# A change to a kernel

A Trainium2 kernel in raw Bass. Each change is traced through the code before it is run; then its result is given, and at the end why.

## The inputs

From the reference program:

~~~python
kernel_name = 'mk_gnn_preln_d4_gnn_r16_dd00a3'
~~~

The reference program's inputs, by name, type and shape:

~~~text
x: float32 [3125, 160]
src: int32 [100000]
dst: int32 [100000]
edge_attr_16: float32 [100000, 16]
edge_attr_3: float32 [100000, 3]
edge_attr_4: float32 [100000, 4]
edge_attr_64: float32 [100000, 64]
edge_attr_8: float32 [100000, 8]
node_vec1: float32 [3125, 1]
L0_gnn_W_skip0: float32 [64, 96]
L0_gnn_W_skip1: float32 [32, 32]
L0_gnn_W_nl0: float32 [64, 64]
L0_gnn_W_nl1: float32 [32, 32]
L0_gnn_W_fc1: float32 [64, 64]
L0_gnn_W_fc2: float32 [64, 224]
L0_gnn_W_out_s: float32 [96, 96]
L0_gnn_W_out_v: float32 [128, 32]
L1_gnn_W_sc_s: float32 [64, 64]
L1_gnn_W_sc_v: float32 [32, 32]
L1_gnn_W1_s: float32 [64, 64]
L1_gnn_W1_v: float32 [32, 32]
L1_gnn_W2_s: float32 [96, 64]
L1_gnn_W2_v: float32 [96, 32]
L1_gnn_W3: float32 [96, 1]
L1_gnn_fcW1: float32 [8, 64]
L1_gnn_fcW2: float32 [64, 192]
L2_gnn_Wfc1: float32 [16, 64]
L2_gnn_Wfc2: float32 [64, 192]
L2_gnn_Wsc0: float32 [64, 64]
L2_gnn_Wsc1: float32 [32, 32]
L2_gnn_Wl1_0: float32 [64, 64]
L2_gnn_Wl1_1: float32 [32, 32]
L2_gnn_Wl2_s: float32 [96, 64]
L2_gnn_Wl2_v: float32 [96, 32]
L2_gnn_Wa: float32 [96, 1]
L3_gnn_gamma_s: float32 [64]
L3_gnn_beta_s: float32 [64]
L3_gnn_gamma_v: float32 [32]
L3_gnn_Ws_src: float32 [64, 64]
L3_gnn_Wv_src: float32 [32, 32]
L3_gnn_Ws_dst: float32 [64, 64]
L3_gnn_Wv_dst: float32 [32, 32]
L3_gnn_W_rbf: float32 [16, 224]
L3_gnn_W_alpha: float32 [96, 64]
L3_gnn_alpha_dot: float32 [1, 4, 16]
L3_gnn_Ws_val: float32 [96, 64]
L3_gnn_Wv_val: float32 [128, 32]
L3_gnn_Wg: float32 [64, 32]
L3_gnn_w2_ss: float32 [64]
L3_gnn_w2_sv: float32 [64]
L3_gnn_w2_vs: float32 [32]
L3_gnn_w2_vv0: float32 [32]
L3_gnn_w2_vv1: float32 [32]
L3_gnn_Ws_vlin: float32 [96, 64]
L3_gnn_Wv_vlin: float32 [128, 32]
L3_gnn_Wps: float32 [64, 64]
L3_gnn_Wpv: float32 [32, 32]
~~~

## The kernel

This version passes the check below. Parts that the changes do not touch are left out, as marked.

~~~python
import itertools
import math
from contextlib import ExitStack
import concourse.bass as bass
from concourse import mybir
ALU = mybir.AluOpType
ACT = mybir.ActivationFunctionType
AX = mybir.AxisListType.X
F32 = mybir.dt.float32
I32 = mybir.dt.int32
I16 = mybir.dt.int16
P = 128
NODES, DIM = 3125, 160
SLOTS = 25
# ... lines 15 to 23 left out
HALF = 13
HALVES = ((0, HALF), (HALF, SLOTS))
# ... lines 26 to 29 left out
S, V = 64, 32
# ... lines 31 to 60 left out
def unrolled(count, stages):
    ahead, behind = min(lag for lag, _ in stages), max(lag for lag, _ in stages)
    for i in range(ahead, count + behind):
        for lag, stage in stages:
            if 0 <= i - lag < count:
                stage(i - lag)
def among_first(g, n):
    return isinstance(g, int) and g < n
def build(nc, a, out, layers=(0, 1, 2, 3)):
    with ExitStack() as ctx:
# ... lines 71 to 104 left out
        def carve():
            at = [0]
            def get(*dims, dt=F32):
                n = math.prod(dims)
# ... lines 109 to 112 left out
                v = v[:, 0:math.prod(dims)]
# ... lines 114 to 121 left out
        bank = ctx.enter_context(nc.psum_tensor("bank", [P, 8, 512], F32))
# ... lines 123 to 161 left out
        one = {n: sem(n) for n in (
            "blocks_zeroed", "weights_ready", "gate_weights_mm", "weights_whole",
            "keys_narrowed", "root_asked", "root_done", "table_in",
            "norm_ends", "normed", "h_ready", "h_turned", "h_in_sbuf", "h_mm", "h_out", "table_done", "sum_ready", "x_ready",
# ... lines 166 to 168 left out
            "scalars_in0", "scalars_in1", "hidden_mm", "hidden_out", "weights_mm", "rows_out", "messages_done",
            "sums_mm", "sums_added", "acc_zeroed", "acc_whole", "acc_turned", "acc_in_sbuf", "acc_mm", "acc_out",
# ... lines 171 to 187 left out
        def edge_views():
# ... lines 189 to 196 left out
            v.turned = g(2, GROUP, P)
# ... lines 198 to 222 left out
        def node_views():
# ... lines 224 to 228 left out
            v.small = g(8, SLOTS)
# ... lines 230 to 235 left out
        Nv = node_views()
        def l3_views():
# ... lines 238 to 252 left out
            v.turns = g(2, GROUP, 9)
# ... lines 254 to 326 left out
        def _(sp):
            n = 0
            def load(dst, src):
                nonlocal n
                sp.dma_start(dst, src).then_inc(loaded, 16)
# ... lines 332 to 334 left out
            load(src_i[:, 0:TILES], a["src"])
# ... lines 336 to 354 left out
            def table_out(l):
                tables = ((node_table[l], fore[:, 0:SLOTS * DIM].rearrange("p (j c) -> p j c", j=SLOTS)),) if l < 3 else \
                    ((src_table, fore[:, 0:SLOTS * DIM].rearrange("p (j c) -> p j c", j=SLOTS)), (dst_table, skip[:, :, 0:DIM]))
                for j0, j1 in HALVES:
                    sp.wait_ge(s.h_out, l * SLOTS + j1)
                    for table, rows in tables:
                        sp.dma_start(table.rearrange("(j p) c -> p j c", p=P)[:, j0:j1, :], rows[:, j0:j1, :]).then_inc(s.table_done, 16)
# ... lines 362 to 407 left out
            def sums_in(j):
                if j >= DEPTH:
                    sp.wait_ge(s.sum_ready, j - DEPTH + 1)
                for c in range(CHAINS):
                    sp.dma_start(Nv.car[:, j % DEPTH, c * 480:(c + 1) * 480],
                                 src_sum[c][j * P:(j + 1) * P, :]).then_inc(carried[j % DEPTH], 16)
            barrier(sp, "sp")
            unrolled(ALL_GROUPS, [(-2, edge_keys), (0, edge_scalars)])
            barrier(sp, "sp")
            unrolled(SLOTS, [(0, sums_in)])
            for l in (1, 2):
                table_out(l)
                barrier(sp, "sp")
                unrolled(ALL_GROUPS, [(0, scalars(l))])
                barrier(sp, "sp")
            if 3 in layers:
# ... lines 424 to 436 left out
                unrolled(GROUPS, [(0, rbf), (5, keep_h)])
# ... lines 438 to 459 left out
                unrolled(ALL_GROUPS, [(0, load_h)])
# ... lines 461 to 463 left out
            sp.dma_start(out[0:HALF * P].rearrange("(j p) c -> p j c", p=P), x[:, 0:HALF, :]).then_inc(moved, 16)
            sp.wait_ge(s.x_ready, 2)
            sp.dma_start(out[HALF * P:whole * P].rearrange("(j p) c -> p j c", p=P), x[:, HALF:whole, :]).then_inc(moved, 16)
# ... lines 467 to 470 left out
        def _(pool):
# ... lines 472 to 512 left out
            unrolled(ALL_GROUPS, [(0, scatter)])
            barrier(pool, "pool")
            for l in (1, 2):
# ... lines 516 to 518 left out
                unrolled(ALL_GROUPS, [(0, gathers_by_src(l))])
                barrier(pool, "pool")
            if 3 in layers:
# ... lines 522 to 532 left out
                unrolled(GROUPS, [(0, gather_both)])
# ... lines 534 to 546 left out
        def _(act):
            own = Steps()
            def wload(dst, src):
                act.dma_start(dst, src).then_inc(weights_in, 16)
# ... lines 551 to 601 left out
            asked = {"roots": 0, "functions": 0}
            def root(t, v):
                asked["roots"] += 1
                act.wait_ge(s.root_asked, asked["roots"])
                act.activation(t, v, ACT.Sqrt).then_inc(s.root_done, 1)
            def function(t, v, of, by=1.0):
                asked["functions"] += 1
                act.wait_ge(s.function_asked, asked["functions"])
                act.activation(t, v, of, scale=by).then_inc(s.function_done, 1)
            root(U.j, U.n2)
            barrier(act, "act")
            def roots(l, j0, j1):
                for row in (0,) if l < 3 else (0, 2, 4):
                    root(stats[:, 8, j0:j1], stats[:, row, j0:j1])
            def features(l):
                at = l * SLOTS
                def stage(j):
                    b = j % 4
                    act.wait_ge(s.normed, 2 * l + (1 if j < HALF else 2))
                    if j >= 4:
                        act.wait_ge(s.h_turned, at + j - 3)
                    if l < 3:
                        act.activation(Nv.h[:, b, 0:S], x[:, j, 0:S], ACT.Relu, bias=stats[:, 1, j:j + 1], scale=stats[:, 0, j:j + 1])
                        act.activation(Nv.h[:, b, S:DIM].rearrange("p (i m) -> p m i", i=3),
                                       x[:, j, S:DIM].rearrange("p (m i) -> p m i", i=3), ACT.Relu,
                                       bias=stats[:, 1, j:j + 1], scale=stats[:, 0, j:j + 1]).then_inc(s.h_ready, 1)
                    else:
                        act.activation(Nv.h[:, b, :], fore[:, j * DIM:(j + 1) * DIM], ACT.Copy).then_inc(s.h_ready, 1)
                return stage
            def features_turned(l):
                at = l * SLOTS
                def stage(j):
                    turn, _, buffer, deep = prep_places(l, j)
                    act.wait_ge(s.h_turned, at + j + 1)
                    if j >= deep:
                        act.wait_ge(s.h_mm, at + j - deep + 1)
                    scalars, vectors = bank[0:64, turn, 0:128], bank[0:96, turn, 128:256]
                    if l < 3:
                        act.activation(Nv.hT[0:64, buffer, 0, :], scalars, ACT.Copy)
                        act.activation(Nv.hT[0:96, buffer, 1, :], vectors, ACT.Copy).then_inc(s.h_in_sbuf, 1)
                    else:
                        act.activation(Nv.hT[0:64, buffer, 0, :], scalars, ACT.Identity, bias=beta_s[:], scale=gamma_s[:])
# ... lines 644 to 652 stand in the diff
                if g >= 2:
                    act.wait_ge(s.fc_mm, 2 * g - 2)
                act.activation(E.hid[0:64, b, :], bank[0:64, 0, :], ACT.Relu).then_inc(s.hid_out, 1)
            def fc_out(g):
                b = g % 2
                if g >= 2:
                    act.wait_ge(s.edges_done, g - 1)
                for i in range(2):
                    act.wait_ge(s.fc_mm, 2 * g + i + 1)
                    act.activation(E.w[:, b, 2 * i:2 * i + 2, :].rearrange("p t c -> p (t c)"), bank[:, 1, 0:448], ACT.Copy).then_inc(s.fc_out, 1)
            def run_out(g):
                b, f = g % 2, SPEC[0]["f"]
                for t in range(GROUP):
                    n = g * GROUP + t
                    if g >= 2:
                        act.wait_ge(put[t], (g - 1) * 16)
                    act.wait_ge(s.run_mm, n + 1)
                    act.activation(E.run[:, b, t * f:(t + 1) * f], bank[:, 6 + n % 2, 0:f], ACT.Copy).then_inc(s.run_out, 1)
            def hidden_out(l):
                at = (l - 1) * ALL_GROUPS
                def stage(g):
# ... lines 674 to 680 left out
            def rows_by_y0(l):
                at = (l - 1) * ALL_GROUPS
                def stage(g):
# ... lines 684 to 690 left out
                    last.then_inc(s.rows_out, 1)
                return stage
            def sums_turned(l):
                at = l * SLOTS
                vec, top = SPEC[l]["vec"], 64 if l == 3 else 96
                def stage(j):
                    turn, _, buffer, deep = post_places(l, j)
                    act.wait_ge(s.acc_turned, at + j + 1)
                    if j >= deep:
                        act.wait_ge(s.acc_mm, at + j - deep + 1)
                    act.activation(Nv.hT[0:top, buffer, 0, :], bank[0:top, turn, 0:128], ACT.Copy)
                    act.activation(Nv.hT[0:vec, buffer, 1:4, :], bank[0:vec, turn, 128:512].rearrange("p (i n) -> p i n", i=3),
                                   ACT.Copy).then_inc(s.acc_in_sbuf, 1)
                return stage
            def sums_out(l):
                conv = conv_view(l)
                def stage(j):
                    place = post_places(l, j)[1]
                    act.wait_ge(s.acc_mm, l * SLOTS + j + 1)
                    by = {1: attr, 2: rcnt}[l][:, j:j + 1] if l in (1, 2) else 1.0
                    act.activation(conv[:, j, :], bank[:, place, 0:OUT_WIDTH[l]], ACT.Copy, scale=by).then_inc(s.acc_out, 1)
                return stage
            def post_windows(l):
                unrolled(SLOTS, [(0, sums_turned(l)), (2, sums_out(l))])
            def after_first():
                turned, out = sums_turned(0), sums_out(0)
                ready, ready_turned = features(1), features_turned(1)
                for j in range(HALF):
                    turned(j)
                    out(j)
                function(skip[:, 0:HALF, 0:96], conv_view(0)[:, 0:HALF, 0:96], ACT.Sigmoid)
                roots(1, 0, HALF)
                ready(0)
                for i in range(SLOTS - HALF):
                    turned(HALF + i)
                    ready(i + 1)
                    ready_turned(i)
                    out(HALF + i)
                ready_turned(HALF - 1)
                function(skip[:, HALF:SLOTS, 0:96], conv_view(0)[:, HALF:SLOTS, 0:96], ACT.Sigmoid)
                roots(1, HALF, SLOTS)
                ready(HALF)
                for j in range(HALF, SLOTS):
                    if j + 1 < SLOTS:
# ... lines 735 to 746 stand in the diff
                act.wait_ge(put[t], ALL_GROUPS * 16)
            barrier(act, "act")
            after_first()
            for l in (1, 2):
                barrier(act, "act")
                unrolled(ALL_GROUPS, [(-1, rows_by_y0(l)), (-3, hidden_out(l))])
                barrier(act, "act")
                if l == 1:
                    after_second()
            if 3 in layers:
                post_windows(2)
                prep(3)
                barrier(act, "act")
                def m1_turned(h):
                    act.wait_ge(s.m1_turned, h + 1)
                    act.activation(T.t1[:, h % 2], bank[:, 1:3, 0:384], ACT.Copy).then_inc(s.m1_in_sbuf, 1)
                def weights_by_y0_3(h):
                    b, at = h // 2 % 2, h % 2 * 2
                    act.wait_ge(s.w3_mm, h + 1)
                    for t in range(2):
                        act.activation(T.w[:, b, at + t, 0:96], bank[:, 0, t * 256:t * 256 + 96], ACT.Copy,
# ... lines 768 to 792 left out
                unrolled(TILES // 2, [(-3, m1_turned), (1, linear_out), (-3, values_out), (0, m2_turned),
# ... lines 794 to 824 left out
                unrolled(ALL_GROUPS, [(-1, spread), (0, places)])
# ... lines 826 to 828 left out
                post_windows(3)
                barrier(act, "act")
        @block.tensor
        def _(pe):
# ... lines 833 to 836 left out
            def features_turns(l):
                def stage(j):
                    turn, _, _, deep = prep_places(l, j)
                    pe.wait_ge(s.h_ready, l * SLOTS + j + 1)
                    if j >= deep:
                        pe.wait_ge(s.h_in_sbuf, l * SLOTS + j - deep + 1)
                    for i, (c0, w) in enumerate([(0, 64), (64, 96)]):
                        last = nc.tensor.transpose(bank[0:w, turn, i * P:(i + 1) * P], Nv.h[:, j % 4, c0:c0 + w], ident[:])
                    last.then_inc(s.h_turned, 1)
                return stage
            def features_products(l):
                def stage(j):
                    _, place, buffer, deep = prep_places(l, j)
                    pe.wait_ge(s.h_in_sbuf, l * SLOTS + j + 1)
                    if j >= deep:
                        pe.wait_ge(s.h_out, l * SLOTS + j - deep + 1)
                    o = bank[:, place, :]
                    if l == 0:
                        to_s, to_v = o[:, 0:160], o[:, 160:352]
                    else:
                        both = o[:, 0:320].rearrange("p (a c) -> p a c", a=2)
                        to_s, to_v = both[:, :, 0:S], both[:, :, S:DIM]
                    nc.tensor.matmul(to_s, Nv.hT[0:64, buffer, 0, :], wt[f"in_s{l}"][:], start=True, stop=True)
                    nc.tensor.matmul(to_v, Nv.hT[0:96, buffer, 1, :], wt[f"in_v{l}"][:], start=True, stop=True).then_inc(s.h_mm, 1)
                return stage
            warmed = itertools.count(1)
            def products_on_x(count):
                for _ in range(count):
                    nc.tensor.matmul(bank[:, OUT_BANKS[3], 0:480], ident[:], x[:, 0:3, :].rearrange("p j c -> p (j c)"),
                                     start=True, stop=True)
            def warm():
# ... lines 868 to 875 stand in the diff
                if g:
                    pe.wait_ge(s.hid_out, g)
                nc.tensor.matmul(bank[0:64, 0, :], wt["fc1_0"][:], E.attr[0:64, b, :], start=True, stop=True).then_inc(s.hid_mm, 1)
            def edge_weights(i):
                def stage(g):
                    b = g % 2
                    pe.wait_ge(s.hid_out, g + 1)
                    if g or i:
                        pe.wait_ge(s.fc_out, 2 * g + i)
                    for t in range(2):
                        at = (2 * i + t) * P
                        last = nc.tensor.matmul(bank[:, 1, t * 224:(t + 1) * 224], E.hid[0:64, b, at:at + P], wt["fc2_0"][:],
                                                start=True, stop=True)
                    last.then_inc(s.fc_mm, 1)
                return stage
            table = fore[:, 0:SLOTS * DIM].rearrange("p (j c) -> p j c", c=DIM)
            held = [pe.alloc_register(f"pe_held{i}") for i in range(16)]
            def window_rows(u):
                if u >= UNITS:
                    return table[:, u - UNITS + 1, :]
                if u % 16 == 0:
# ... lines 897 to 900 left out
            def rows_by_dst(g):
# ... lines 902 to 905 left out
                for i in range(2):
                    rows = window_rows(2 * g + i)
                    for t in (2 * i, 2 * i + 1):
                        last = nc.tensor.matmul(rows_mm(b)[:, t, 0:DIM], E.turned[:, b, t, :], rows, start=True, stop=True)
# ... lines 910 to 957 left out
            def sums_turns(l):
                vec = SPEC[l]["vec"]
                top = 64 if l == 3 else 96
                def stage(j):
                    turn, _, _, deep = post_places(l, j)
                    if l == 0:
                        pe.wait_ge(s.sum_ready, j + 1)
                        rows = Nv.sum[:, j % 2, :]
# ... lines 966 to 974 left out
            def sums_products(l):
                vec, out_s = SPEC[l]["vec"], SPEC[l]["out_s"]
                top = 64 if l == 3 else 96
                def stage(j):
                    _, place, buffer, deep = post_places(l, j)
                    pe.wait_ge(s.acc_in_sbuf, l * SLOTS + j + 1)
                    if j >= deep:
                        pe.wait_ge(s.acc_out, l * SLOTS + j - deep + 1)
                    o = bank[:, place, :]
                    last = nc.tensor.matmul(o[:, 0:out_s], Nv.hT[0:top, buffer, 0, :], wt[f"out_s{l}"][:], start=True, stop=True)
                    for i in range(3):
                        last = nc.tensor.matmul(o[:, out_s + V * i:out_s + V * (i + 1)], Nv.hT[0:vec, buffer, 1 + i, :], wt[f"out_v{l}"][:],
                                                start=True, stop=True)
                    if l in (1, 2):
                        last = nc.tensor.matmul(o[:, 160:161], Nv.hT[0:96, buffer, 0, :], wt[f"out_a{l}"][:], start=True, stop=True)
                    last.then_inc(s.acc_mm, 1)
                return stage
            def post_windows(l):
                unrolled(SLOTS, [(0, sums_turns(l)), (2, sums_products(l))])
            def after_first():
                turns, products = sums_turns(0), sums_products(0)
                ready, ready_products = features_turns(1), features_products(1)
                for j in range(HALF):
                    turns(j)
                    products(j)
                for i in range(SLOTS - HALF):
                    turns(HALF + i)
                    ready(i)
                    products(HALF + i)
                    ready_products(i)
                ready(HALF - 1)
                ready_products(HALF - 1)
                pe.wait_ge(s.h_out, SLOTS + HALF)
                warm()
# ... lines 1009 to 1015 stand in the diff
            after_first()
            for l in (1, 2):
                barrier(pe, "pe")
                unrolled(ALL_GROUPS, [(0, sums_by_window(l)), (-2, weights_by_hidden(l)), (-3, hidden_by_scalars(l))])
                barrier(pe, "pe")
                post_windows(l)
                if l == 1:
                    prep(2)
            if 3 in layers:
                prep(3)
                barrier(pe, "pe")
                def edge_w3(h):
                    g, b, at = h // 2, h // 2 % 2, h % 2 * 2
                    if at == 0:
                        pe.wait_ge(s.rbf_in1 if b else s.rbf_in0, 16 * (g // 2 + 1))
                    if h:
                        pe.wait_ge(s.w3_out, h)
                    for t in range(2):
                        last = nc.tensor.matmul(bank[:, 0, t * 256:t * 256 + 224], T.rb[0:16, b, (at + t) * P:(at + t + 1) * P],
                                                wt["rbf"][:], start=True, stop=True)
                    last.then_inc(s.w3_mm, 1)
# ... lines 1037 to 1072 left out
                unrolled(TILES // 2, [(-3, turn_m1), (1, linear), (-3, values), (0, turn_m2), (-6, edge_w3)])
# ... lines 1074 to 1121 left out
                unrolled(ALL_GROUPS, [(0, attended)])
                barrier(pe, "pe")
                products_on_x(WARM)
                post_windows(3)
                barrier(pe, "pe")
        @block.vector
        def _(dve):
# ... lines 1129 to 1137 left out
            asked = {"roots": 0, "functions": 0}
# ... lines 1139 to 1143 left out
            def inverse_root(v, width, eps, t, r):
                V_.tensor_scalar(v, v, 1.0 / width, eps, ALU.mult, ALU.add).then_inc(dve_own, c.step())
                asked_of_act(s.root_asked, s.root_done, "roots")
# ... lines 1147 to 1248 left out
                    scale(f"{w}{l}", down)
                scale(f"out_a{l}", down * (0.1 if l == 1 else 1.0))
            scale("rbf", r3, 160, 192)
            scale("rbf", r2, 192, 224)
            for at, rows, col, by in ((64, 32, 0, r3), (96, 32, 1, r2), (32, 32, 2, r2), (96, 32, 2, r2)):
                V_.tensor_scalar(w2[at:at + rows, col:col + 1], w2[at:at + rows, col:col + 1], by, None, ALU.mult).then_inc(dve_own, c.step())
                dve.wait_ge(dve_own, c.n)
            tt(U.j[0:96, 0:64], wt["val_s"][:, 96:160], alpha_dot[0:96], ALU.mult).then_inc(dve_own, c.step())
            dve.wait_ge(dve_own, c.n)
            V_.tensor_reduce(wt["val_s"][:, 160:164], U.j[0:96, 0:64].rearrange("p (h c) -> p h c", h=4), AX, ALU.add).then_inc(dve_own, c.step())
            dve.wait_ge(dve_own, c.n)
            scale("val_s", 0.2, 160, 164)
            V_.tensor_scalar(alpha_dot[:], alpha_dot[:], 0.8, None, ALU.mult).then_inc(dve_own, c.step())
            dve.wait_ge(dve_own, c.n)
            V_.tensor_scalar(wt["lin_s"][:], wt["lin_s"][:], w2[0:96, 0:1], None, ALU.mult).then_inc(dve_own, c.step())
            dve.wait_ge(dve_own, c.n)
            V_.tensor_scalar(wt["lin_x"][:], wt["lin_x"][:], w2[:, 1:2], None, ALU.mult).then_inc(dve_own, c.step())
            dve.wait_ge(dve_own, c.n)
            V_.tensor_scalar(wt["lin_yz"][:], wt["lin_yz"][:], w2[:, 2:3], None, ALU.mult).then_inc(dve_own, c.step())
            dve.wait_ge(dve_own, c.n)
            dve.wait_ge(dve_own, c.n)
# ... lines 1270 to 1294 stand in the diff
                dve.wait_ge(dve_own, c.n)
                if l == 3:
                    tt(hs, xs, bc(scale0, 2, DIM), ALU.mult).then_inc(dve_own, c.step())
                    dve.wait_ge(dve_own, c.n)
                    tt(hs, hs, bc(shift0, 2, DIM), ALU.add).then_inc(dve_own, c.step())
                    dve.wait_ge(dve_own, c.n)
# ... lines 1301 to 1306 stand in the diff
                    mean_var(hs[:, :, 0:S], S, 3, 2, 1e-5, ns, j0, j1)
                    tt(ns, hs[:, :, 0:S], bc(stats[:, 3, j0:j1], 2, S), ALU.subtract).then_inc(dve_own, c.step())
                    dve.wait_ge(dve_own, c.n)
# ... lines 1310 to 1317 stand in the diff
                    dve.wait_ge(dve_own, c.n)
                    inverse_root(stats[:, 4, j0:j1], V, 1e-5, stats[:, 8, j0:j1], stats[:, 9, j0:j1])
                    for i in range(3):
                        tt(nv[:, :, V * i:V * (i + 1)], hv[:, :, i:3 * V:3], bc(stats[:, 4, j0:j1], 2, V), ALU.mult).then_inc(dve_own, c.step())
                        dve.wait_ge(dve_own, c.n)
                dve.wait_ge(dve_own, c.n)
                dve.sem_inc(s.normed, 1)
            def rows_out(l):
                def stage(j):
                    dve.wait_ge(s.h_mm, l * SLOTS + j + 1)
                    o = bank[:, prep_places(l, j)[1], :]
                    row = fore[:, j * DIM:(j + 1) * DIM]
                    if l == 0:
                        V_.tensor_copy(row[:, 0:S], o[:, 0:64])
                        V_.tensor_copy(row[:, S:DIM], o[:, 160:256])
                        V_.tensor_copy(skip[:, j, 0:96], o[:, 64:160])
                        V_.tensor_copy(skip[:, j, 96:192], o[:, 256:352]).then_inc(s.h_out, 1)
                    elif l < 3:
                        V_.tensor_scalar(row, o[:, 0:DIM], attr[:, j:j + 1], None, ALU.mult)
                        V_.tensor_scalar(skip[:, j, 0:DIM], o[:, DIM:2 * DIM], attr[:, j:j + 1], None, ALU.mult).then_inc(s.h_out, 1)
                    else:
                        V_.tensor_copy(row, o[:, 0:DIM])
                        V_.tensor_copy(skip[:, j, 0:DIM], o[:, DIM:2 * DIM]).then_inc(s.h_out, 1)
                return stage
            def prep(l):
                for j0, j1 in HALVES:
                    norm(l, j0, j1)
                unrolled(SLOTS, [(0, rows_out(l))])
            def select(g, to):
                return tt(to, bc(in_window[:, g * GROUP:(g + 1) * GROUP], 2, P), bc(column[:], 1, GROUP), ALU.is_equal)
            def keys_by_place(g):
# ... lines 1349 to 1352 left out
                for t in range(GROUP):
                    u = 2 * g + t // 2
                    last = V_.tensor_scalar(E.turned[:, b, t, :], E.keys[:, g % DEPTH, t, 1, :], place[:, u:u + 1], None, ALU.is_equal)
                last.then_inc(s.turned_keys, 1)
            def edges(g):
# ... lines 1358 to 1370 left out
                xs, xv = rows[:, :, 0:S], rows[:, :, S:DIM].rearrange("p t (i c) -> p t i c", c=V)
# ... lines 1372 to 1381 left out
                tt(t0, w[:, :, 64:128], xs, ALU.mult).then_inc(dve_own, c.step())
# ... lines 1383 to 1401 left out
                tt(msg[:, :, 0:S], w[:, :, 0:64], xs, ALU.mult).then_inc(dve_own, c.step())
# ... lines 1403 to 1419 left out
            def edges_by_window(l):
# ... lines 1421 to 1427 left out
                def stage(g):
# ... lines 1429 to 1434 left out
                    xs, xv = rows[:, :, 0:S], rows[:, :, S:DIM].rearrange("p t (i c) -> p t i c", c=V)
# ... lines 1436 to 1446 left out
                    tt(t0, w[:, :, 96:160], xs, ALU.mult).then_inc(dve_own, c.step())
# ... lines 1448 to 1455 left out
                    dve.wait_ge(s.rows_out, at + g + 1)
# ... lines 1457 to 1459 left out
                    tt(blocks[:, :, :, S:96], bc(w[:, :, S:96], 2, 3), scaled[:, :, S:DIM].rearrange("p t (i c) -> p t i c", c=V),
                       ALU.mult).then_inc(dve_own, c.step())
                    if g:
                        dve.wait_ge(s.sums_added, 2 * at + 2 * g - 1)
                    else:
                        dve.wait_ge(dve_own, parts + 4)
                    tt(msg[:, :, S:96], t2, w[:, :, 160:192], ALU.mult).then_inc(s.messages_done, 1)
                if f == 385:
                    for b in range(2):
                        V_.memset(W.msg[:, b].rearrange("p (t c) -> p t c", c=385)[:, :, 384:385], 1.0).then_inc(dve_own, c.step())
                unrolled(ALL_GROUPS, [(0, stage)])
                add(2 * ALL_GROUPS - 3)
                dve.wait_ge(s.sums_added, 2 * at + 2 * ALL_GROUPS - 2)
                add(2 * ALL_GROUPS - 2)
                dve.wait_ge(s.sums_added, 2 * at + 2 * ALL_GROUPS - 1)
                add(2 * ALL_GROUPS - 1)
                dve.wait_ge(dve_own, c.n)
                dve.sem_inc(dve_own, c.reset())
            def add_to_x(res, j0, j1):
                xs = x[:, j0:j1, :]
                tt(xs[:, :, 0:S], xs[:, :, 0:S], res[:, :, 0:S], ALU.add).then_inc(dve_own, c.step())
# ... lines 1481 to 1487 stand in the diff
                    V_.scalar_tensor_tensor(conv, conv, 1.0 / 32.0, kept, ALU.mult, ALU.add).then_inc(dve_own, c.step())
                    asked_of_act(s.function_asked, s.function_done, "functions")
                    tt(res[:, :, 0:S], conv[:, :, 0:S], kept[:, :, 0:S], ALU.mult).then_inc(dve_own, c.step())
                    for i in range(3):
                        tt(res[:, :, S + V * i:S + V * (i + 1)], conv[:, :, 96 + V * i:128 + V * i], kept[:, :, S:96], ALU.mult).then_inc(dve_own, c.step())
                    dve.wait_ge(dve_own, c.n)
                    add_to_x(res, j0, j1)
                elif l == 1:
                    turns, whole = Nv.small[:, :, j0:j1], Nv.smi[:, j0:j1]
                    V_.tensor_scalar(turns[:, 0, :], conv[:, :, 160], 1.0 / (2 * math.pi), None, ALU.mult).then_inc(dve_own, c.step())
                    dve.wait_ge(dve_own, c.n)
                    V_.tensor_copy(whole, turns[:, 0, :]).then_inc(dve_own, c.step())
                    dve.wait_ge(dve_own, c.n)
                    V_.tensor_copy(turns[:, 1, :], whole).then_inc(dve_own, c.step())
                    dve.wait_ge(dve_own, c.n)
                    tt(turns[:, 2, :], turns[:, 0, :], turns[:, 1, :], ALU.subtract).then_inc(dve_own, c.step())
                    dve.wait_ge(dve_own, c.n)
                    V_.tensor_scalar(turns[:, 3, :], turns[:, 2, :], 0.25, None, ALU.add).then_inc(dve_own, c.step())
                    dve.wait_ge(dve_own, c.n)
                    for _ in range(2):
                        V_.tensor_scalar(turns[:, 6:8, :], turns[:, 2:4, :], 0.5, None, ALU.is_gt).then_inc(dve_own, c.step())
                        dve.wait_ge(dve_own, c.n)
                        tt(turns[:, 2:4, :], turns[:, 2:4, :], turns[:, 6:8, :], ALU.subtract).then_inc(dve_own, c.step())
                        dve.wait_ge(dve_own, c.n)
                        V_.tensor_scalar(turns[:, 6:8, :], turns[:, 2:4, :], -0.5, None, ALU.is_lt).then_inc(dve_own, c.step())
                        dve.wait_ge(dve_own, c.n)
                        tt(turns[:, 2:4, :], turns[:, 2:4, :], turns[:, 6:8, :], ALU.add).then_inc(dve_own, c.step())
                        dve.wait_ge(dve_own, c.n)
                    asked_of_act(s.function_asked, s.function_done, "functions")
# ... lines 1517 to 1523 stand in the diff
                    tt(res, conv[:, :, 0:DIM], conv[:, :, 160:161].broadcast_to([P, j1 - j0, DIM]), ALU.mult).then_inc(dve_own, c.step())
                    dve.wait_ge(dve_own, c.n)
                    tt(res, res, kept[:, :, 0:DIM], ALU.add).then_inc(dve_own, c.step())
                    dve.wait_ge(dve_own, c.n)
                    add_to_x(res, j0, j1)
                else:
                    add_to_x(conv, j0, j1)
            def sums(j):
                f = SPEC[0]["f"]
                dve.wait_ge(carried[j % DEPTH], 16 * CHAINS * (j // DEPTH + 1))
                if j >= 2:
                    dve.wait_ge(s.acc_turned, j - 1)
                car, o = Nv.car[:, j % DEPTH, :], Nv.sum[:, j % 2, 0:f]
                tt(o, car[:, 0:f], car[:, f:2 * f], ALU.add).then_inc(dve_own, c.step())
                tt(car[:, 2 * f:3 * f], car[:, 2 * f:3 * f], car[:, 3 * f:4 * f], ALU.add).then_inc(dve_own, c.step())
                dve.wait_ge(dve_own, c.n)
                tt(o, o, car[:, 2 * f:3 * f], ALU.add).then_inc(s.sum_ready, 1)
            def after_first():
                out = rows_out(1)
                for j in range(HALF):
                    sums(j)
                tail(0, 0, HALF)
                norm(1, 0, HALF)
                for i in range(SLOTS - HALF):
                    sums(HALF + i)
                    out(i)
                out(HALF - 1)
                tail(0, HALF, SLOTS)
                norm(1, HALF, SLOTS)
                for j in range(HALF, SLOTS):
                    out(j)
            def sums_whole(l):
                if l == 2:
                    V_.tensor_scalar(rcnt[:], acc_view(2)[:, :, 384], 1.0, None, ALU.max).then_inc(dve_own, c.step())
                    dve.wait_ge(dve_own, c.n)
                    V_.reciprocal(rcnt[:], rcnt[:]).then_inc(dve_own, c.step())
                    dve.wait_ge(dve_own, c.n)
                    tt(rcnt[:], rcnt[:], attr[:], ALU.mult).then_inc(dve_own, c.step())
                    dve.wait_ge(dve_own, c.n)
                if l == 3:
                    acc = acc_view(3)
                    V_.tensor_scalar(Nv.rden, acc[:, :, 160:164], 1e-16, None, ALU.add).then_inc(dve_own, c.step())
                    dve.wait_ge(dve_own, c.n)
                    V_.reciprocal(Nv.rden, Nv.rden).then_inc(dve_own, c.step())
                    dve.wait_ge(dve_own, c.n)
                    for lo in range(0, 160, V):
                        part = acc[:, :, lo:lo + V].rearrange("p j (h c) -> p j h c", h=4)
                        tt(part, part, bc(Nv.rden, 3, 8), ALU.mult).then_inc(dve_own, c.step())
                    dve.wait_ge(dve_own, c.n)
# ... lines 1573 to 1582 stand in the diff
            prep(0)
            done_with_own()
            barrier(dve, "dve")
            unrolled(ALL_GROUPS, [(-2, keys_by_place), (0, edges)])
            dve.wait_ge(dve_own, c.n)
            dve.sem_inc(dve_own, c.reset())
            barrier(dve, "dve")
            after_first()
            done_with_own()
            for l in (1, 2):
                barrier(dve, "dve")
                edges_by_window(l)
                barrier(dve, "dve")
                if l == 1 or 3 in layers:
                    after_windows(l)
                    done_with_own()
            if 3 in layers:
                barrier(dve, "dve")
                def planes(ap):
                    return ap.rearrange("p t (i c) -> p t i c", i=3)
                q, u, nine = T.nine[:, :, 0:3, :], planes(T.u), T.nine
                def nine_products(v, g):
                    tt(nine.rearrange("p t (r i) c -> p t r i c", r=3), bc(v, 2, 3),
                       bc(T.turns[:, g % 2].rearrange("p t (r i) -> p t r i", r=3), 4, V), ALU.mult).then_inc(dve_own, c.step())
# ... lines 1607 to 1609 left out
                def m1(g):
# ... lines 1611 to 1617 left out
                    V_.tensor_copy(T.turns[:, b].rearrange("p t (r i) -> p t r i", r=3), windows_of_y).then_inc(dve_own, c.step())
                    turned = c.n
# ... lines 1620 to 1624 left out
                    dve.wait_ge(dve_own, turned)
# ... lines 1626 to 1684 left out
                unrolled(GROUPS, [(-1, m1), (0, m2), (2, edge_out)])
# ... lines 1686 to 1808 left out
                unrolled(ALL_GROUPS, [(0, weigh)])
# ... lines 1810 to 1817 left out
                for j0, j1 in HALVES:
                    tail(3, j0, j1)
# ... lines 1820 to 1832 left out
def laid_out(inputs):
# ... lines 1834 to 1843 left out
    for name in ("src", "dst"):
# ... lines 1845 to 1877 left out
~~~

## The check

Each version is built for the chip and then run in the instruction-level simulator with its race detector on. The run must end, and the outputs must be finite and agree with the reference within bounds. A version can fail by a data race, a semaphore race, a deadlock, NaN or inf, wrong values, a read of memory that it has not written, or a refusal by the build. The simulator fills memory that was never written with NaN and refuses most reads of bytes that still belong to an earlier tile.

## Change 1, to the kernel above

~~~diff
--- before.py
+++ after.py
@@ -644,9 +644,10 @@
                         act.activation(Nv.hT[0:96, buffer, 1, :], vectors, ACT.Copy, scale=gamma_v[:]).then_inc(s.h_in_sbuf, 1)
                 return stage
             def prep(l):
+                ready, ready_turned = features(l), features_turned(l)
                 for j0, j1 in HALVES:
                     roots(l, j0, j1)
-                unrolled(SLOTS, [(-1, features(l)), (0, features_turned(l))])
+                    unrolled(j1 - j0, [(-1, lambda i: ready(j0 + i)), (0, lambda i: ready_turned(j0 + i))])
             def relu_out(g):
                 b = g % 2
                 act.wait_ge(s.hid_mm, g + 1)
@@ -735,12 +736,32 @@
                         ready(j + 1)
                     ready_turned(j)
             def after_second():
-                post_windows(1)
-                for j0, j1 in HALVES:
-                    function(Nv.small[:, 4:6, j0:j1], Nv.small[:, 2:4, j0:j1], ACT.Sin, 2 * math.pi)
-                    roots(2, j0, j1)
-                unrolled(SLOTS, [(-1, features(2)), (0, features_turned(2))])
-            prep(0)
+                turned, out = sums_turned(1), sums_out(1)
+                ready, ready_turned = features(2), features_turned(2)
+                for i in range(SLOTS + 2):
+                    if i < SLOTS:
+                        turned(i)
+                    if i >= 2:
+                        out(i - 2)
+                    if i == HALF + 5:
+                        function(Nv.small[:, 4:6, 0:HALF], Nv.small[:, 2:4, 0:HALF], ACT.Sin, 2 * math.pi)
+                roots(2, 0, HALF)
+                ready(0)
+                for j in range(HALF):
+                    if j + 1 < HALF:
+                        ready(j + 1)
+                    ready_turned(j)
+                    if j == 2:
+                        function(Nv.small[:, 4:6, HALF:SLOTS], Nv.small[:, 2:4, HALF:SLOTS], ACT.Sin, 2 * math.pi)
+                roots(2, HALF, SLOTS)
+                ready(HALF)
+                for j in range(HALF, SLOTS):
+                    if j + 1 < SLOTS:
+                        ready(j + 1)
+                    ready_turned(j)
+            for j0, j1 in HALVES:
+                roots(0, j0, j1)
+            unrolled(SLOTS, [(-1, features(0)), (0, features_turned(0))])
             barrier(act, "act")
             unrolled(ALL_GROUPS, [(0, run_out), (-2, fc_out), (-3, relu_out)])
             for t in range(GROUP):
@@ -868,8 +889,12 @@
                 pe.wait_ge(s.norm_ends, next(warmed))
                 products_on_x(WARM)
             def prep(l):
+                turns, products = features_turns(l), features_products(l)
                 warm()
-                unrolled(SLOTS, [(0, features_turns(l)), (2, features_products(l))])
+                unrolled(HALF, [(0, turns), (2, products)])
+                pe.wait_ge(s.h_out, l * SLOTS + HALF)
+                warm()
+                unrolled(SLOTS - HALF, [(0, lambda i: turns(HALF + i)), (2, lambda i: products(HALF + i))])
             def hidden(g):
                 b = g % 2
                 pe.wait_ge(s.attr_in1 if b else s.attr_in0, arrived(g, 2))
@@ -1009,7 +1034,8 @@
                 for j in range(HALF, SLOTS):
                     ready(j)
                     ready_products(j)
-            prep(0)
+            warm()
+            unrolled(SLOTS, [(0, features_turns(0)), (2, features_products(0))])
             barrier(pe, "pe")
             unrolled(ALL_GROUPS, [(0, sums), (-2, edge_weights(0)), (-2, rows_by_dst), (-2, edge_weights(1)), (-3, hidden)])
             barrier(pe, "pe")
@@ -1270,25 +1296,33 @@
             dve.sem_inc(dve_own, c.reset())
             barrier(dve, "dve")
             big = Nv.big.rearrange("p (j c) -> p j c", c=DIM)
-            def mean_var(src, width, mean, rstd, eps, scratch, j0, j1, ends=False):
+            def mean_var(src, width, mean, rstd, eps, scratch, j0, j1, ends=False, among=None):
                 m, r = stats[:, mean, j0:j1], stats[:, rstd, j0:j1]
                 V_.tensor_reduce(m, src, AX, ALU.add).then_inc(dve_own, c.step())
+                if among:
+                    among()
                 dve.wait_ge(dve_own, c.n)
                 V_.tensor_scalar(m, m, 1.0 / width, None, ALU.mult).then_inc(dve_own, c.step())
                 dve.wait_ge(dve_own, c.n)
                 if ends:
                     dve.sem_inc(s.norm_ends, 1)
                 tt(scratch, src, bc(m, 2, width), ALU.subtract).then_inc(dve_own, c.step())
+                if among:
+                    among()
                 dve.wait_ge(dve_own, c.n)
                 tt(scratch, scratch, scratch, ALU.mult).then_inc(dve_own, c.step())
+                if among:
+                    among()
                 dve.wait_ge(dve_own, c.n)
                 V_.tensor_reduce(r, scratch, AX, ALU.add).then_inc(dve_own, c.step())
+                if among:
+                    among()
                 dve.wait_ge(dve_own, c.n)
                 inverse_root(r, width, eps, stats[:, 8, j0:j1], stats[:, 9, j0:j1])
-            def norm(l, j0, j1):
+            def norm(l, j0, j1, among=None):
                 xs, hs = x[:, j0:j1, :], big[:, j0:j1, :]
                 scale0, shift0 = stats[:, 0, j0:j1], stats[:, 1, j0:j1]
-                mean_var(xs, DIM, 1, 0, 1e-5, hs, j0, j1, ends=j1 == SLOTS and l < 3)
+                mean_var(xs, DIM, 1, 0, 1e-5, hs, j0, j1, ends=l == 2 or j1 == SLOTS and l < 3, among=among)
                 tt(shift0, shift0, scale0, ALU.mult).then_inc(dve_own, c.step())
                 dve.wait_ge(dve_own, c.n)
                 V_.tensor_scalar(shift0, shift0, -1.0, None, ALU.mult).then_inc(dve_own, c.step())
@@ -1301,6 +1335,8 @@
                     V_.tensor_scalar(hs, hs, 0.0, None, ALU.max).then_inc(dve_own, c.step())
                     dve.wait_ge(dve_own, c.n)
                     tt(xs, xs, hs, ALU.add).then_inc(dve_own, c.step())
+                    if among:
+                        among()
                     dve.wait_ge(dve_own, c.n)
                     normed = fore[:, j0 * DIM:j1 * DIM].rearrange("p (j c) -> p j c", c=DIM)
                     ns, nv = normed[:, :, 0:S], normed[:, :, S:DIM]
@@ -1310,8 +1346,7 @@
                     tt(ns, ns, bc(stats[:, 2, j0:j1], 2, S), ALU.mult).then_inc(dve_own, c.step())
                     dve.wait_ge(dve_own, c.n)
                     hv = hs[:, :, S:DIM]
-                    if j1 == SLOTS:
-                        dve.sem_inc(s.norm_ends, 1)
+                    dve.sem_inc(s.norm_ends, 1)
                     tt(nv, hv, hv, ALU.mult).then_inc(dve_own, c.step())
                     dve.wait_ge(dve_own, c.n)
                     V_.tensor_reduce(stats[:, 4, j0:j1], nv, AX, ALU.add).then_inc(dve_own, c.step())
@@ -1481,7 +1516,7 @@
                 for i in range(3):
                     tt(xs[:, :, S + i:DIM:3], xs[:, :, S + i:DIM:3], res[:, :, S + V * i:S + V * (i + 1)], ALU.add).then_inc(dve_own, c.step())
                 dve.wait_ge(dve_own, c.n)
-            def tail(l, j0, j1):
+            def tail(l, j0, j1, among=None):
                 dve.wait_ge(s.acc_out, l * SLOTS + j1)
                 conv, res, kept = conv_view(l)[:, j0:j1, :], big[:, j0:j1, :], skip[:, j0:j1, :]
                 if l == 0:
@@ -1517,7 +1552,11 @@
                     tt(res, kept[:, :, 0:DIM], bc(turns[:, 5, :], 2, DIM), ALU.mult).then_inc(dve_own, c.step())
                     tt(conv[:, :, 0:DIM], conv[:, :, 0:DIM], bc(turns[:, 4, :], 2, DIM), ALU.mult).then_inc(dve_own, c.step())
                     dve.wait_ge(dve_own, c.n)
+                    if among:
+                        among()
                     tt(res, res, conv[:, :, 0:DIM], ALU.add).then_inc(dve_own, c.step())
+                    if among:
+                        among()
                     dve.wait_ge(dve_own, c.n)
                     add_to_x(res, j0, j1)
                 elif l == 2:
@@ -1573,10 +1612,16 @@
                 dve.sem_inc(s.acc_whole, 1)
             def after_windows(l):
                 sums_whole(l)
-                for j0, j1 in HALVES:
-                    tail(l, j0, j1)
-                    norm(l + 1, j0, j1)
-                unrolled(SLOTS, [(0, rows_out(l + 1))])
+                mapped, out = iter(range(HALF)), rows_out(l + 1)
+                def among():
+                    for j in itertools.islice(mapped, 2):
+                        out(j)
+                tail(l, 0, HALF)
+                norm(l + 1, 0, HALF)
+                tail(l, HALF, SLOTS, among if l == 1 else None)
+                norm(l + 1, HALF, SLOTS, among)
+                for j in itertools.chain(mapped, range(HALF, SLOTS)):
+                    out(j)
             def done_with_own():
                 dve.wait_ge(dve_own, c.n)
                 dve.sem_inc(dve_own, c.reset())
~~~

### Trace

1. The hunks, in order.
- ACT `prep`: `roots` and the features windows now run half by half. It touches `root_asked`, `normed`, `h_turned`, `h_mm`.
- ACT `after_second`: Sin for the first half moves into the post windows at `i == HALF + 5`, and Sin for the second half moves after `ready_turned(2)`. Layer 0 prep is written out as before.
- PE `prep`: two halves, with `h_out` and a second `warm()` between them. It writes bank `OUT_BANKS[3]` and reads `x[:, 0:3]`.
- PE layer 0: written out as before.
- DVE `mean_var`/`norm`: `among` hooks. `norm_ends` is now raised in both halves for layers 2 and 3.
- DVE `tail`: hooks for l == 1.
- DVE `after_windows`: `rows_out` of rows 0..12 moves inside the second half's tail and norm. It writes `fore` and `skip` rows 0..12 and raises `h_out`.

2. Are the lambdas safe? `lambda i: ready(j0 + i)` is called inside `unrolled` in the same trip, so j0 is 0, then 13. Half 0 gives j = 0..12 and half 1 gives j = 13..24. Each stage is met once.

3. `norm_ends` counts. Layer 0 raises once, layer 1 once, layer 2 twice (`ends=l == 2 or ...`), and layer 3 twice (the bare `dve.sem_inc`, with `ends` false). The total is 6. PE's `next(warmed)` is called once for layer 0, once in `after_first`, and twice in each of `prep(2)` and `prep(3)`, giving thresholds 1..6. The counts match.

4. First Sin, deadlock? ACT reaches it after `turned(18)` and `out(16)`. DVE's `tail(1, 0, HALF)` waits for `acc_out` 25 + 13 = 38, met by `out(12)` at i = 14. DVE then asks. PE's printed products need only `acc_in_sbuf` and `acc_out`, so nothing circular arises.

5. Second Sin. It follows `ready_turned(2)`, which needs `turns(2)`. PE does `turns(0)`, `turns(1)`, `turns(2)`, `products(0)`, none of which needs `h_out`. DVE asks for it in `tail(1, HALF, SLOTS)` before any `among`. ACT requests stay in order: root 2/first half, Sin second half, root 2/second half. DVE issues the same order.

6. Layer 2, second root. DVE has then written 2 × 2 rows in `tail` and 4 × 2 in `mean_var`: 12 rows, `h_out` = 62. ACT must finish `ready_turned(12)`, needing `turns(12)`, which comes after `products(9)`, whose `h_out` need is relative 10 - deep. That is met. Row 12 follows after the norm, raising `h_out` to 63 for PE's second warm.

7. Layer 3, second root. `tail(2, ...)` gets no hook, so only 8 rows precede the first `inverse_root`. `turns(12)` follows `products(9)`, needing relative `h_out` 10 - deep. `ready_turned(12)` needs `h_mm` 13 - deep, so `products(12 - deep)`. With deep 2 that is `products(10)`, needing `h_out` 9 against 8: a hang. With deep 3 it is `products(9)`, needing 7, and deep 4 is looser. `prep_places` is left out, so no hang is shown. After the root, two rows come at the `xs` add, and the rest follow the norm.

8. Do early rows overwrite anything live? For l == 1, `among` first runs after `acc_out` 50, so every accumulator turn is finished. `skip[:, j]` for j < 13 is disjoint from `kept` over 13..24. `fore` row j is written after `h_mm` j. For layer 3 ACT's read of that row precedes it through `h_ready`, `h_turned`, `h_in_sbuf`. Where `conv_view(1)` lies is not printed.

9. Same-engine reads on DVE: `among` stands after a stepped instruction and before its `dve.wait_ge(dve_own, c.n)`. The row writes touch neither `stats` nor `big` rows 13..24, and the wait for the producer remains.

10. The warm matmuls' operand: `x[:, 0:3]` is complete before `norm_ends` in layer 2 (`add_to_x` ends with a wait). In layer 3 it is complete after the `xs` add's wait. No later write to those rows meets the warm.

11. The second warm's bank: PE waits `h_out` for 13 rows first, so DVE has read every product. `products(12)` waited for ACT's last turn copy. Closed by `pe.wait_ge(s.h_out, l * SLOTS + HALF)`.

12. The first warm of `prep(2)`: who still reads PSUM? PE has issued `products(24)` of `post_windows(1)`, which waited only for `acc_out` 25 + 25 - deep. So the last results may still be unread by ACT's `act.activation(conv[:, j, :], bank[:, place, 0:OUT_WIDTH[l]], ...)`. Formerly `norm_ends` 3 came from `norm(2, HALF, SLOTS)`, behind `tail(1, HALF, SLOTS)` and its `acc_out` 50. Every ACT read was finished by then.

13. Now it comes from `norm(2, 0, HALF)`. Its chain is `acc_out` 38, then `function_done` of the first Sin, which ACT issues after `out(16)`. Then come `add_to_x`, the reduce and the mean. `dve.sem_inc(s.norm_ends, 1)` stands before `inverse_root`, so no root is needed yet. Nothing in that chain covers ACT's `out(17)` to `out(24)`. PE program order covers only up to `acc_out` 50 - deep.

14. So `nc.tensor.matmul(bank[:, OUT_BANKS[3], 0:480], ...)` is unordered with ACT's last `deep` reads. If `OUT_BANKS[3]` is one of the post places, as the rotation suggests (with four banks, `out(23)` reads it), PE writes a bank that ACT has yet to read. The PSUM page of the Trainium skill says a TensorE write and a ScalarE read on one bank and quadrant must be kept apart, with no arbitration by the chip. `post_places` is left out, so the bank identity is inferred. The guard at the second warm shows that this bank does serve as an output place in the prep windows.

15. Is layer 3's first warm alike? There `norm_ends` follows `inverse_root` for rows 0 and 2. ACT runs `roots(3, 0, HALF)` after `post_windows(2)`, and ScalarE is strict FIFO. `root_done` therefore covers the reads.

16. Could timing hide step 14? After Sin, DVE has several passes over 2080 elements, while ACT has six turned copies and eight outs. The spans are comparable, but a detector that follows semaphores needs no overlap in time.

17. Weighing: the counts and request orders agree. A hang needs deep 2, which is not shown. The lost `acc_out` 50 ordering before layer 2's first warm is the strongest fault and is met before layer 3. The forecast is a race on the PSUM output bank between PE's warm matmul and ACT's `sums_out(1)`, subject to the unseen bank table.

Verdict before the run: it fails with a data race (chance of passing: 36 in 100).

### Result

The version failed with a data race.

~~~text
PsumBankConflict: PSUM bank conflict (core 0): PE WRITE(bank) and the earlier Activation READ(bank) both use PSUM bank 7, partitions 0-31, and nothing orders them: the earlier instruction is Activation instruction #2940 and engine PE is only synchronized with Activation instructions through #2938.
Prior Instruction I-16827 : ACT Activation wait:S[acc_mm]>=49 out=[dt.float32@fore_set+3703:[[5600, 128], [1, 161]]] in=[dt.float32@bank_set+3584:[[4096, 128], [1, 161]], 0, dt.float32@attr_set+23:[[25, 128], [1, 1]], 0] func=ActivationFunctionType.Copy  update:S[acc_out]++1
Current Instruction I-40853 :  PE Matmult wait:S[norm_ends]>=3 out=[dt.float32@bank_set+3584:[[4096, 128], [1, 480]]] in=[dt.float32@x_set:[[4000, 128], [1, 480]], dt.float32@ident_set:[[128, 128], [1, 128]]] start_tensor_calc=True stop_tensor_calc=True tile_size=(128, 128) tile_position=(0, 0) 
~~~

## Trying a fix

Steps 12 to 14 found this fault. The earlier READ is `sums_out(1)` at j = 23: `attr_set+23`, `acc_mm` 25 + 23 + 1 = 49. The WRITE is the warm matmul behind `norm_ends` >= 3, on bank 7. The repair tried here orders `acc_out` 50 before that matmul.

~~~diff
--- before.py
+++ after.py
@@ -891,4 +891,5 @@
             def prep(l):
                 turns, products = features_turns(l), features_products(l)
+                pe.wait_ge(s.acc_out, l * SLOTS)
                 warm()
                 unrolled(HALF, [(0, turns), (2, products)])
~~~

In `prep(2)` the wait asks for 50, the full count of ACT's layer 1 outs; in `prep(3)` it asks for 75, which `post_windows(2)` supplies. ACT reaches `out(24)` without any of PE's prep work, and the first Sin needs only `acc_out` 38, so no cycle arises. The early `norm_ends` stays. The remaining risk is a hidden fault in the early rows or the layer 3 root of step 7, where a `deep` of 2 would hang; `OUT_BANKS[3]` makes four output places likely. Chance of passing: 86 in 100.

The patched version passed the check.

The run confirms that the race is gone and that the check finds no further fault behind it; the patched version was not run on a chip. The patch cures the fault. It gives up the overlap of the first warm in `prep(2)` with layer 1's last outs; in `prep(3)` the wait adds no order. "needs only `acc_out` 38" is false: ACT issues that Sin after `out(16)`. Four output places were a guess at left-out lines.

## Why change 1 failed

The rule comes from the message, and the Trainium skill's PSUM page agrees: accesses by two engines to one bank and quadrant must be ordered. Before the change, the warm waited behind the second half's tail, which covered every read. A chip is exposed as well: overlap raises the collision error, and an earlier write destroys sums not yet read. Whether the timing overlaps there is not run.

The trace in hindsight. The forecast was right, by the reported cause: steps 12 to 14 decided it.

Step 14 took the bank from a guess, since `post_places` is left out; the message confirms it. Step 12 is false in "waited only for `acc_out`", and step 13 repeats it for PE's program order: `products(24)` also waits for `acc_in_sbuf` 50, which ACT's `turned(24)` raises after `out(21)`. That is the #2938 of the message, two instructions before `out(23)`, so the unordered reads are `out(22)` to `out(24)`. Step 14's "last `deep` reads" holds only if `deep` is 3.

Step 16 is false in "six turned copies": `turned(19)` to `turned(24)` are six stages with two activations each, so twelve, beside the eight outs.

Step 7 left open a hang at `deep` 2. The patched version keeps those lines and passed, so no such hang occurs. Step 8's doubt about where `conv_view(1)` lies is settled by the message: row 23 starts at `fore_set+3703`, which is 23 × 161. Row 13 then starts at 2093, and the early rows 0..12 end before 2080.

Step 1 is false where it moves all of rows 0..12 inside the second half's tail and norm: the hooks write rows 0..11 in layer 2, as step 6 counts, and rows 0..9 in layer 3. The rest follow the norm. Step 9 is false for the first hook in `tail`, which stands after `dve.wait_ge(dve_own, c.n)` and before the next `tt`. That does no harm, since the wait is still met before the values are read.

To carry over. When a semaphore is raised earlier or once more so that another engine can start sooner, list every wait that stood behind the old increment. For a dummy matmul into a shared PSUM bank, check that the last reads of that bank are still covered.
